# A change to a kernel

A Trainium2 kernel in Tile. Each change is traced through the code before it is run; then its result is given, and at the end why.

## The inputs

From the reference program:

~~~python
kernel_name = 'mk_macaron_d2_jaxref_r8_e0b0c8'
~~~

The reference program's inputs, by name, type and shape:

~~~text
L0_attn_x: float32 [4, 512, 128]
L0_attn_wq: float32 [128, 128]
L0_attn_wk: float32 [128, 128]
L0_attn_wv: float32 [128, 128]
L0_attn_out_w: float32 [128, 128]
L0_attn_out_b: float32 [128]
L0_ffn_q_node_w: float32 [15, 128]
L0_ffn_q_node_b: float32 [15]
L0_ffn_q_w1: float32 [16, 128, 64]
L0_ffn_q_b1: float32 [16, 64]
L0_ffn_q_w2: float32 [16, 64, 128]
L0_ffn_q_b2: float32 [16, 128]
L0_ffn_k_node_w: float32 [15, 128]
L0_ffn_k_node_b: float32 [15]
L0_ffn_k_w1: float32 [16, 128, 64]
L0_ffn_k_b1: float32 [16, 64]
L0_ffn_k_w2: float32 [16, 64, 128]
L0_ffn_k_b2: float32 [16, 128]
L0_ffn_v_node_w: float32 [15, 128]
L0_ffn_v_node_b: float32 [15]
L0_ffn_v_w1: float32 [16, 128, 64]
L0_ffn_v_b1: float32 [16, 64]
L0_ffn_v_w2: float32 [16, 64, 128]
L0_ffn_v_b2: float32 [16, 128]
L1_attn_norm_w: float32 [128]
L1_attn_W_in: float32 [128, 512]
L1_attn_conv_w: float32 [256, 4]
L1_attn_conv_b: float32 [256]
L1_attn_W_x: float32 [256, 96]
L1_attn_W_dt: float32 [64, 256]
L1_attn_b_dt: float32 [256]
L1_attn_A_log: float32 [256, 16]
L1_attn_D: float32 [256]
L1_attn_W_out: float32 [256, 128]
L1_ffn_gate_w: float32 [8, 128]
L1_ffn_gate_bias: float32 [8]
L1_ffn_w1: float32 [8, 256, 128]
L1_ffn_w2: float32 [8, 128, 256]
L1_ffn_w3: float32 [8, 256, 128]
L1_ffn_sw1: float32 [256, 128]
L1_ffn_sw2: float32 [128, 256]
L1_ffn_sw3: float32 [256, 128]
~~~

## The kernel

This version passes the check below.

~~~python
from contextlib import ExitStack
import ml_dtypes
import numpy as np
import concourse.bacc as bacc
import concourse.bass as bass
import concourse.tile as tile
from concourse import mybir
from concourse._compat import with_exitstack
from concourse.bass import ts
from concourse.bass_utils import run_bass_kernel_spmd
F32 = mybir.dt.float32
F32R = mybir.dt.float32r
BF16 = mybir.dt.bfloat16
I32 = mybir.dt.int32
AF = mybir.ActivationFunctionType
ALU = mybir.AluOpType
AX = mybir.AxisListType
P = 128
B, S, D = 4, 512, 128
NT = S // P
EPS = 1e-5
LEAVES, LEAF_W, DEPTH = 16, 64, 4
NODES = LEAVES - 1
NCH = LEAVES * LEAF_W // P
TREES = 3
ALL_LEAVES = TREES * LEAVES
CONST_ROW = TREES * NODES
ONES_ROW = ALL_LEAVES
LEAF_LO = 64
OFF = 2.0**100
K2 = 15
HEADS, HD = 16, 8
HALF = HEADS // 2
FAR = 2.0**100
R_BIAS, R_HH, R_LH, R_HL, R_MAX = 0, 24, 56, 88, 120
EXPERTS, INTER = 8, 256
NST, RANK = 16, 64
DIN = 256
CH = P // NST
@with_exitstack
def macaron(ctx: ExitStack, tc: tile.TileContext, t: dict, stages: int = 6):
    nc = tc.nc
    const = ctx.enter_context(tc.tile_pool(name="const", bufs=1))
    wp = ctx.enter_context(tc.tile_pool(name="work", bufs=1))
    pmm = ctx.enter_context(tc.tile_pool(name="pmm", bufs=6, space=bass.MemoryType.PSUM))
    pac = ctx.enter_context(tc.tile_pool(name="pac", bufs=2, space=bass.MemoryType.PSUM))
    def mm_tile():
        return pmm.tile([P, S], F32, tag="mm", name="mm")
    def ac_tile():
        return pac.tile([P, S], F32, tag="ac", name="ac")
    def tiny(shape, tag, bufs=2, dtype=F32):
        return wp.tile(shape, dtype, tag=tag, name=tag, bufs=bufs)
    def k2(name, dtype=F32):
        return wp.tile([P, S], dtype, tag="k2", name=name, bufs=K2)
    def k4(name, shape=(2, S), dtype=F32):
        return wp.tile([P, *shape], dtype, tag="k4", name=name, bufs=6)
    def k8(name, shape, dtype=F32):
        return wp.tile([P, *shape], dtype, tag="k8", name=name, bufs=5)
    def w4(name, shape=(2, S), dtype=F32R):
        return wp.tile([P, *shape], dtype, tag="w4", name=name, bufs=8)
    def w4s(name, shape=(2, S), dtype=F32R):
        return wp.tile([P, *shape], dtype, tag="w4s", name=name, bufs=4)
    def load(name, engine, dtype=F32):
        src = t[name]
        dst = const.tile(list(src.shape), dtype, tag=f"c_{name}", name=f"c_{name}")
        engine.dma_start(out=dst, in_=src)
        return dst
    def move(out, in_):
        nc.sync.dma_start(out=out.bitcast(F32), in_=in_.bitcast(F32))
    def flat(a):
        return a if len(a.shape) == 2 else a.rearrange("p a b -> p (a b)")
    def split(hi, lo, src, by=None):
        nc.scalar.copy(hi, src)
        (by or nc.gpsimd).tensor_sub(lo, src, hi)
    def load_split(name, src, shape, alloc_hi, alloc_lo, engine, by=None):
        raw = k4("stage", shape)
        engine.dma_start(out=raw, in_=src)
        split(alloc_hi, alloc_lo, raw, by)
    def const_split(name, engine):
        src = t[name]
        hi = const.tile(list(src.shape), F32R, tag=f"h_{name}", name=f"h_{name}")
        lo = const.tile(list(src.shape), F32R, tag=f"l_{name}", name=f"l_{name}")
        load_split(name, src, list(src.shape)[1:], hi, lo, engine)
        return hi, lo
    def mm3(ps, lhs, rhs, start=True, stop=True):
        (lh, ll), (rh, rl) = lhs, rhs
        nc.tensor.matmul(ps, lhsT=lh, rhs=rl, start=start, stop=False)
        nc.tensor.matmul(ps, lhsT=ll, rhs=rh, start=False, stop=False)
        nc.tensor.matmul(ps, lhsT=lh, rhs=rh, start=False, stop=stop)
    x = []
    for b in range(B):
        xb = const.tile([P, NT, D], F32, tag=f"x{b}", name=f"x{b}")
        x.append(xb)
    nc.sync.dma_start(out=x[0], in_=t["x"][0].rearrange("(n p) d -> p n d", p=P))
    ident = load("ident", nc.scalar)
    small = load("small", nc.scalar)
    nodes = const_split("nodes", nc.scalar)
    leafpath = load("leafpath", nc.scalar, BF16)
    path = load("path", nc.scalar, BF16)
    at = {}
    col = 0
    for name, n in SMALL:
        at[name] = small[:, col : col + n]
        col += n
    b1 = tiny([TREES * NCH, P], "b1", 1)
    nc.scalar.dma_start(out=b1, in_=t["fff_b1"])
    for k in range(3):
        part = tiny([TREES * NCH, P], f"b1_{k}", 1, BF16)
        nc.vector.tensor_copy(part, b1)
        nc.scalar.dma_start(out=path[ONES_ROW + k : ONES_ROW + k + 1, :, :], in_=part)
        if k < 2:
            nc.vector.tensor_sub(b1, b1, part)
    fw1, fw2 = [], []
    for k in range(TREES):
        for lst, n, shape in ((fw1, "fff_w1", [NCH * P]), (fw2, "fff_w2", [NCH, D])):
            weight = w4s if k == 2 else w4
            hi, lo = weight(f"{n}_{k}h", shape), weight(f"{n}_{k}l", shape)
            load_split(n, t[f"{n}_{k}"], shape, hi, lo, nc.sync, nc.vector if k == 0 else None)
            lst.append((hi, lo))
        if k == 0:
            for b in range(1, B):
                nc.sync.dma_start(out=x[b], in_=t["x"][b].rearrange("(n p) d -> p n d", p=P))
    raw = k4("stage", [TREES, D])
    nc.sync.dma_start(out=raw, in_=t["fff_b2"])
    fb2 = const.tile([P, TREES, D], F32R, tag="fb2", name="fb2")
    nc.scalar.copy(fb2, raw)
    nc.vector.tensor_sub(fb2[LEAF_LO:], raw[LEAF_LO:], fb2[LEAF_LO:])
    rope = load("rope", nc.gpsimd)
    aw = [const_split(f"attn_w{k}", nc.gpsimd) for k in range(5)]
    out_w = load("out_w", nc.gpsimd)
    out_b = load("out_b", nc.gpsimd)
    later = load("later", nc.gpsimd, BF16)
    later_t = load("later_t", nc.gpsimd, BF16)
    ident_h = load("ident_h", nc.gpsimd, BF16)
    gate_w = const_split("gate_w", nc.gpsimd)
    lower = load("lower", nc.gpsimd)
    w_in = const_split("w_in", nc.gpsimd)
    w_x = load("w_x", nc.gpsimd)
    w_dt = load("w_dt", nc.gpsimd)
    w_out = load("w_out", nc.gpsimd)
    gather = load("gather", nc.gpsimd)
    bc = load("bc", nc.gpsimd)
    spread_r = const.tile([P, CH, P], F32R, tag="spread_r", name="spread_r")
    raw = k4("stage", [CH, P])
    nc.gpsimd.dma_start(out=raw, in_=t["spread"])
    nc.scalar.copy(spread_r, raw)
    def inverse_root(out, in_, eps):
        shape = list(out.shape)
        v, y, s = tiny(shape, "ir_v"), tiny(shape, "ir_y"), tiny(shape, "ir_s")
        nc.vector.tensor_scalar_add(v, in_, eps)
        nc.vector.tensor_scalar(
            y.bitcast(I32), v.bitcast(I32), -0.5, float(0x5F3759DF), ALU.mult, ALU.add
        )
        for k in range(3):
            nc.vector.tensor_mul(s, y, y)
            nc.vector.scalar_tensor_tensor(s, s, -0.5, v, ALU.mult, ALU.mult)
            nc.vector.scalar_tensor_tensor(out if k == 2 else y, s, 1.5, y, ALU.add, ALU.mult)
    def stats(b):
        st = tiny([P, NT, 6], "bn")
        mv = tiny([P, NT, 2], "mv")
        for i in range(NT):
            nc.vector.bn_stats(st[:, i, :], x[b][:, i, :])
        for i in range(NT):
            nc.vector.bn_aggr(mv[:, i, :], st[:, i, :])
        rstd = tiny([P, NT], "rstd")
        inverse_root(rstd, mv[:, :, 1], EPS)
        return mv, rstd
    def layer_norm(b, mv, rstd):
        ln = k2("ln")
        for i in range(NT):
            nc.gpsimd.tensor_scalar(
                ln[:, ts(i, P)], x[b][:, i, :], mv[:, i, 0:1], rstd[:, i : i + 1], ALU.subtract, ALU.mult
            )
        return ln
    def transposed(src):
        ps = mm_tile()
        for i in range(NT):
            nc.tensor.transpose(ps[:, ts(i, P)], src[:, ts(i, P)], ident)
        return ps
    def features(src, scale=None):
        ps = transposed(src)
        hi = wp.tile([P, S], F32R, tag="xh", name="xh", bufs=2)
        lo = wp.tile([P, S], F32R, tag="xl", name="xl", bufs=2)
        if scale is None:
            nc.scalar.copy(hi, ps)
            nc.vector.tensor_sub(lo, ps, hi)
        else:
            nc.scalar.mul(hi, ps, scale)
            nc.vector.scalar_tensor_tensor(lo, ps, scale, hi, ALU.mult, ALU.subtract)
        return hi, lo
    def tree_layer(b):
        mv, rstd = stats(b)
        xn = features(layer_norm(b, mv, rstd))
        ps = mm_tile()
        mm3(ps, nodes, xn)
        bits = wp.tile([P, S], BF16, tag="bits", name="bits", bufs=2)
        nc.vector.tensor_scalar(bits, ps, at["node_b"], 0.0, ALU.add, ALU.is_ge)
        ps = mm_tile()
        nc.tensor.matmul(ps, lhsT=leafpath, rhs=bits, start=True, stop=True)
        miss = wp.tile([P, S], BF16, tag="miss", name="miss", bufs=2)
        nc.vector.tensor_scalar(miss, ps, 0.0, None, ALU.not_equal)
        sel = wp.tile([P, S], F32R, tag="sel", name="sel", bufs=1)
        nc.vector.tensor_scalar(sel, ps, 0.0, None, ALU.is_equal)
        qk = []
        v = None
        for k in range(TREES):
            acc = ac_tile()
            for c in range(NCH):
                ps = mm_tile()
                mm3(ps, [m[:, ts(c, P)] for m in fw1[k]], xn, stop=False)
                nc.tensor.matmul(ps, lhsT=path[:, k * NCH + c, :], rhs=miss, start=False, stop=True)
                h = k2("hh", F32R), k2("hl", F32R)
                nc.scalar.activation(h[0], ps, AF.Relu)
                nc.vector.scalar_tensor_tensor(h[1], ps, 0.0, h[0], ALU.max, ALU.subtract)
                mm3(acc, [m[:, c, :] for m in fw2[k]], h, start=(c == 0), stop=False)
            nc.tensor.matmul(acc, lhsT=fb2[:, k, :], rhs=sel, start=False, stop=True)
            if k < 2:
                hi = k2("qkh", F32R)
                lo = k2("qkl", F32R)
                scale = D**-0.5 if k == 0 else 1.0
                nc.scalar.mul(hi, acc, scale)
                nc.vector.scalar_tensor_tensor(lo, acc, scale, hi, ALU.mult, ALU.subtract)
                qk.append((hi, lo))
            else:
                vf, v = k2("vf"), k2("v")
                nc.scalar.copy(vf, acc)
                nc.vector.tensor_copy(v, transposed(vf))
        out = ac_tile()
        den, nmx = tiny([P, NT], "den"), tiny([P, NT], "nmx")
        for i in range(NT):
            ps = mm_tile()
            mm3(ps, [m[:, ts(i, P)] for m in qk[0]], qk[1])
            nc.vector.tensor_reduce(nmx[:, i : i + 1], ps, AX.X, ALU.max, negate=True)
            p = k2("p")
            nc.scalar.activation(
                p, ps, AF.Exp, bias=nmx[:, i : i + 1], accum_out=den[:, i : i + 1]
            )
            pt = k2("pT")
            (nc.vector.tensor_copy if i % 2 else nc.scalar.copy)(pt, transposed(p))
            for j in range(NT):
                nc.tensor.matmul(
                    out[:, ts(i, P)],
                    lhsT=pt[:, ts(j, P)],
                    rhs=v[:, ts(j, P)],
                    start=(j == 0),
                    stop=(j == NT - 1),
                )
            half = tiny([P, 1], "half")
            nc.vector.reciprocal(half, den[:, i : i + 1])
            nc.vector.tensor_scalar_mul(half, half, 0.5)
            nc.vector.scalar_tensor_tensor(
                x[b][:, i, :], out[:, ts(i, P)], half, x[b][:, i, :], ALU.mult, ALU.add
            )
    def head_consts():
        qs, ks = [], []
        for n, lst, name in ((4, qs, "q_bias"), (2, ks, "k_bias")):
            for u in range(n):
                stack = k4("stack", dtype=F32R)
                nc.gpsimd.memset(stack.bitcast(F32), 1.0)
                for g in range(2):
                    raw = k2("bias")
                    nc.sync.dma_start(out=raw[:R_HH], in_=t[name][u % 2, g])
                    nc.scalar.copy(stack[:R_HH, g, :], raw[:R_HH])
                lst.append(stack)
        vv = k8("vv", (NT, HEADS, 32))
        nc.gpsimd.memset(vv, 0.0)
        nc.gpsimd.memset(vv[:, :, :, HD : HD + 1], 1.0)
        return qs, ks, vv
    def head_layer(b, consts):
        all_qs, ks, vv = consts
        mv, rstd = stats(b)
        xn = features(layer_norm(b, mv, rstd))
        nc.gpsimd.tensor_add(x[b], x[b], out_b.unsqueeze(1).to_broadcast([P, NT, D]))
        parts = []
        for k in range(2):
            r = [k2("rot"), k2("rot")]
            for m in range(2):
                ps = mm_tile()
                mm3(ps, aw[2 * k + m], xn)
                nc.vector.tensor_mul(r[m], ps, rope[:, m, :])
            nc.gpsimd.tensor_add(r[0], r[0], r[1])
            scale = HD**-0.5 if k == 0 else 1.0
            hi, lo = k2("rh", F32R), k2("rl", F32R)
            nc.scalar.mul(hi, r[0], scale)
            nc.vector.scalar_tensor_tensor(lo, r[0], scale, hi, ALU.mult, ALU.subtract)
            parts.append((hi, lo))
        (qh, ql), (kh, kl) = parts
        ps = mm_tile()
        for i in range(NT):
            mm3(ps[:, ts(i, P)], [m[:, ts(i, P)] for m in xn], aw[4])
        nc.scalar.copy(
            vv[:, :, :, :HD], ps.rearrange("p (n h d) -> p n h d", n=NT, h=HEADS)
        )
        o = k2("o")
        for u in range(2):
            qs = all_qs[b % 2 * 2 + u]
            half = slice(u * 64, u * 64 + 64)
            for row, q, k in ((R_HH, qh, kh), (R_LH, ql, kh), (R_HL, qh, kl)):
                move(ks[u][row : row + 32], k[half])
                move(qs[row : row + 32], q[half])
            km = []
            for g in range(2):
                m = k8("km", (4, S), F32R)
                for j in range(4):
                    nc.gpsimd.tensor_scalar(
                        m[:, j, :], ks[u][:, g, :], at["head"][:, j : j + 1], None, ALU.mult
                    )
                km.append(m)
            nmx = tiny([P, NT, HALF], "hmax")
            for g in range(2):
                for i in range(NT):
                    kw = (i + 1) * P
                    each = (4, 2, 1, 1)[i]
                    for j0 in range(0, 4, each):
                        view = mm_tile()[:, : each * kw].rearrange("p (h k) -> p h k", h=each)
                        for n in range(each):
                            nc.tensor.matmul(
                                view[:, n, :],
                                lhsT=qs[:R_MAX, g, ts(i, P)],
                                rhs=km[g][:R_MAX, j0 + n, :kw],
                                start=True,
                                stop=False,
                            )
                            nc.tensor.matmul(
                                view[:, n, i * P :], lhsT=ident_h, rhs=later, start=False, stop=True
                            )
                        out = nmx.rearrange("p n (j g) -> p n j g", g=2)[:, i, j0 : j0 + each, g]
                        nc.vector.tensor_reduce(out, view, AX.X, ALU.max, negate=True)
            ps = ac_tile()
            for i in range(NT):
                nc.tensor.transpose(ps[:HALF, ts(i, P)], nmx[:, i, :], ident)
            mh, ml = k2("mh", F32R), k2("ml", F32R)
            nc.scalar.copy(mh[:HALF], ps[:HALF])
            nc.vector.tensor_sub(ml[:HALF], ps[:HALF], mh[:HALF])
            move(qs[R_MAX : R_MAX + 4], mh[:HALF])
            move(qs[R_MAX + 4 :], ml[:HALF])
            for g in range(2):
                acc = ac_tile()
                for kt in range(NT):
                    n = S - kt * P
                    prob = []
                    each = (1, 1, 2, 4)[kt]
                    for j0 in range(0, 4, each):
                        view = mm_tile()[:, : each * n].rearrange("p (h k) -> p h k", h=each)
                        for j in range(each):
                            nc.tensor.matmul(
                                view[:, j, :],
                                lhsT=km[g][:, j0 + j, ts(kt, P)],
                                rhs=qs[:, g, kt * P :],
                                start=True,
                                stop=False,
                            )
                            nc.tensor.matmul(
                                view[:, j, :P], lhsT=ident_h, rhs=later_t, start=False, stop=True
                            )
                        pt = k2("pt")[:, : each * n].rearrange("p (h k) -> p h k", h=each)
                        nc.scalar.activation(pt, view, AF.Exp)
                        prob += [pt[:, j, :] for j in range(each)]
                    for j in range(4):
                        h = u * HALF + 2 * j + g
                        nc.tensor.matmul(
                            acc[32 * j : 32 * j + 32, kt * P :],
                            lhsT=vv[:, kt, h, :],
                            rhs=prob[j],
                            start=(kt == 0),
                            stop=(kt == NT - 1),
                        )
                mixed = k2("mixed")
                nc.scalar.copy(mixed, acc)
                ps = transposed(mixed).rearrange("p (n j c) -> p n j c", n=NT, j=4)
                rden = tiny([P, NT, 4], "rden")
                nc.vector.reciprocal(rden, ps[:, :, :, HD])
                view = o.rearrange("p (n u j g d) -> p n u j g d", n=NT, u=2, j=4, g=2)
                nc.vector.tensor_mul(
                    view[:, :, u, :, g, :],
                    ps[:, :, :, :HD],
                    rden.unsqueeze(3).to_broadcast([P, NT, 4, HD]),
                )
        oT = k2("oT")
        nc.scalar.copy(oT, transposed(o))
        ps = ac_tile()
        for i in range(NT):
            nc.tensor.matmul(ps[:, ts(i, P)], lhsT=oT[:, ts(i, P)], rhs=out_w, start=True, stop=True)
        nc.vector.tensor_add(flat(x[b]), flat(x[b]), ps)
    def split_experts():
        for e in range(0, EXPERTS + 1, 2):
            n = min(2, EXPERTS + 1 - e)
            hi, lo = k8("moe_h", [2, 2 * INTER], F32R), k8("moe_l", [2, 2 * INTER], F32R)
            load_split(
                "moe", t["moe_w13"][:, e : e + n, :], [n, 2 * INTER], hi[:, :n], lo[:, :n], nc.sync
            )
            for k, part in enumerate((hi, lo)):
                move(t["moe_parts"][:, k, e : e + n, :], part[:, :n])
    def expert_seconds():
        w2 = []
        for k in range(3):
            n = 2 if k == 2 else 8
            w = tiny([P, n, D], "moe_w2", 1) if k == 2 else k8("moe_w2", [n, D])
            nc.sync.dma_start(out=w, in_=t["moe_w2"][:, 8 * k : 8 * k + n, :])
            w2 += [w[:, c, :] for c in range(n)]
        return w2
    def expert_firsts(e):
        n = min(2, EXPERTS + 1 - e)
        parts = []
        for k in range(2):
            w = w4s("moe_w13", (2, 2 * INTER))
            move(w[:, :n], t["moe_parts"][:, k, e : e + n, :])
            parts.append(w)
        return [[w[:, k, :] for w in parts] for k in range(n)]
    def expert_layer(b, w2, last):
        mv, rstd = stats(b)
        xn = features(layer_norm(b, mv, rstd))
        E = EXPERTS
        ps = ac_tile()
        mm3(ps[:E], gate_w, xn)
        lgT = k2("lgT")
        nc.scalar.copy(lgT[:E], ps[:E])
        ps = ac_tile()
        for i in range(NT):
            nc.tensor.transpose(ps[:, ts(i, E)], lgT[:E, ts(i, P)], ident[:E, :E])
        lg = ps[:, : NT * E].rearrange("p (n e) -> p n e", e=E)
        def g(name, shape):
            return tiny([P, *shape], f"g_{name}", 1)
        top, tot = g("top", [NT]), g("tot", [NT])
        ex, sc, bi, rank = (g(n, [NT, E]) for n in ("ex", "sc", "bi", "rank"))
        comb = tiny([P, NT, E], "comb")
        gt, eq = g("gt", [NT, E, E]), g("eq", [NT, E, E])
        def over(a):
            return a.unsqueeze(2).to_broadcast([P, NT, E])
        nc.vector.tensor_reduce(top, lg, AX.X, ALU.max)
        nc.vector.tensor_sub(ex, lg, over(top))
        nc.scalar.activation(ex, ex, AF.Exp)
        nc.vector.tensor_reduce(tot, ex, AX.X, ALU.add)
        nc.vector.reciprocal(tot, tot)
        nc.vector.tensor_mul(sc, ex, over(tot))
        nc.vector.tensor_add(bi, sc, at["gate_b"].unsqueeze(1).to_broadcast([P, NT, E]))
        other = bi.unsqueeze(2).to_broadcast([P, NT, E, E])
        own = bi.unsqueeze(3).to_broadcast([P, NT, E, E])
        nc.vector.tensor_tensor(gt, other, own, ALU.is_gt)
        nc.vector.tensor_tensor(eq, other, own, ALU.is_equal)
        nc.vector.tensor_mul(eq, eq, lower.unsqueeze(1).to_broadcast([P, NT, E, E]))
        nc.vector.tensor_add(gt, gt, eq)
        nc.vector.tensor_reduce(rank, gt, AX.X, ALU.add)
        nc.vector.tensor_scalar(rank, rank, 1.5, 0.25, ALU.is_lt, ALU.mult)
        nc.vector.tensor_mul(comb, rank, sc)
        w13 = []
        for e in range(E + 1):
            if e % 2 == 0:
                w13 += expert_firsts(e)
            h = []
            for c in range(2):
                ps1, ps3 = mm_tile(), mm_tile()
                mm3(ps1, [m[:, ts(c, P)] for m in w13[e]], xn)
                mm3(ps3, [m[:, ts(2 + c, P)] for m in w13[e]], xn)
                u = k2("u")
                nc.scalar.activation(u, ps1, AF.Tanh, scale=0.5)
                nc.vector.scalar_tensor_tensor(u, u, 1.0, ps1, ALU.add, ALU.mult)
                nc.vector.tensor_mul(u, u, ps3)
                h.append(u)
            acc = ac_tile()
            for i in range(NT):
                for c in range(2):
                    nc.tensor.matmul(
                        acc[:, ts(i, P)],
                        lhsT=h[c][:, ts(i, P)],
                        rhs=w2[e * 2 + c],
                        start=(c == 0),
                        stop=(c == 1),
                    )
            if e < E:
                y = k2("y")
                nc.vector.tensor_mul(
                    y.rearrange("p (n d) -> p n d", n=NT),
                    acc.rearrange("p (n d) -> p n d", n=NT),
                    comb[:, :, e : e + 1].to_broadcast([P, NT, D]),
                )
                nc.gpsimd.tensor_add(flat(x[b]), flat(x[b]), y)
            else:
                nc.vector.scalar_tensor_tensor(
                    flat(x[b]), acc, 0.25, flat(x[b]), ALU.mult, ALU.add
                )
        if last:
            store(b)
    def state_consts():
        A = const.tile([P, 2 * NST], F32, tag="A", name="A")
        nc.scalar.activation(A, at["A_log"], AF.Exp)
        nc.vector.tensor_scalar_mul(A, A, -1.0)
        taps = const.tile([P, 10], F32, tag="taps", name="taps")
        nc.vector.tensor_scalar_mul(taps, at["conv"], 0.5)
        nc.vector.tensor_scalar_mul(w_out, w_out, 0.5)
        return A, taps
    def state_layer(b, consts):
        A, taps = consts
        mv, rstd = stats(b)
        rms = tiny([P, NT], "rms")
        nc.vector.tensor_mul(rms, rstd, rstd)
        nc.vector.tensor_mul(rms, rms, mv[:, :, 1])
        inverse_root(rms, rms, EPS)
        ln = layer_norm(b, mv, rstd)
        nc.gpsimd.tensor_add(flat(x[b]), flat(x[b]), ln)
        hid = k2("hid")
        for i in range(NT):
            nc.gpsimd.tensor_scalar(
                hid[:, ts(i, P)], ln[:, ts(i, P)], rms[:, i : i + 1], None, ALU.mult
            )
        xn = features(hid, at["norm_w"])
        xs, sz, conv = (w4(n, dtype=F32) for n in ("xs", "sz", "conv"))
        for c in range(2):
            ps = mm_tile()
            mm3(ps, [m[:, ts(c, P)] for m in w_in], xn)
            tap = taps[:, c * 4 : c * 4 + 4]
            cv = conv[:, c, :]
            nc.vector.tensor_scalar(cv, ps, tap[:, 3:4], taps[:, 8 + c : 9 + c], ALU.mult, ALU.add)
            for k in range(1, 4):
                nc.vector.scalar_tensor_tensor(
                    cv[:, k:], ps[:, : S - k], tap[:, 3 - k : 4 - k], cv[:, k:], ALU.mult, ALU.add
                )
        nc.scalar.activation(xs, conv, AF.Tanh)
        nc.vector.scalar_tensor_tensor(xs, xs, 1.0, conv, ALU.add, ALU.mult)
        for c in range(2):
            ps = mm_tile()
            mm3(ps, [m[:, ts(2 + c, P)] for m in w_in], xn)
            nc.scalar.activation(sz[:, c, :], ps, AF.Tanh, scale=0.5)
            nc.vector.scalar_tensor_tensor(sz[:, c, :], sz[:, c, :], 1.0, ps, ALU.add, ALU.mult)
        ps = mm_tile()
        for c in range(2):
            nc.tensor.matmul(ps, lhsT=w_x[:, c, :], rhs=xs[:, c, :], start=(c == 0), stop=(c == 1))
        xd = k2("xd")
        nc.scalar.copy(xd, ps)
        bcs = w4("bcs", dtype=F32)
        for k in range(2):
            ps = mm_tile()
            nc.tensor.matmul(ps, lhsT=bc[:, k, :], rhs=xd, start=True, stop=True)
            nc.scalar.copy(bcs[:, k, :], ps)
        e, u, pos, dt = (w4(n, dtype=F32) for n in ("e", "u", "pos", "dt"))
        for c in range(2):
            ps = mm_tile()
            nc.tensor.matmul(ps, lhsT=w_dt[:, ts(c, P)], rhs=xd, start=True, stop=True)
            b_dt = at["b_dt"][:, c : c + 1]
            nc.scalar.activation(e[:, c, :], ps, AF.Abs, bias=b_dt)
            nc.vector.tensor_scalar(pos[:, c, :], ps, b_dt, 0.0, ALU.add, ALU.max)
        nc.scalar.activation(e, e, AF.Exp, scale=-1.0)
        nc.vector.tensor_scalar_add(u, e, 1.0)
        nc.scalar.activation(dt, u, AF.Ln)
        nc.vector.scalar_tensor_tensor(u, u, 1.0, e, ALU.subtract, ALU.subtract)
        nc.gpsimd.tensor_sub(pos, pos, u)
        nc.vector.tensor_add(dt, dt, pos)
        dtx = e
        nc.gpsimd.tensor_mul(dtx, dt, xs)
        stacks = []
        for c in range(2):
            stack = k8("stack", (2, 2, S), F32R)
            for m, src in enumerate((dt, dtx)):
                lo = k2("lo", dtype=F32R)
                for k, half in enumerate((slice(0, 64), slice(64, P))):
                    nc.scalar.copy(stack[half, m, k, :], src[half, c, :])
                    nc.gpsimd.tensor_sub(lo[half], src[half, c, :], stack[half, m, k, :])
                move(stack[64:, m, 0, :], lo[:64])
                move(stack[:64, m, 1, :], lo[64:])
            stacks.append(stack)
        ps_y = []
        for c in range(2):
            acc = ac_tile()
            for a in range(4):
                hcs = []
                for g in range(4):
                    tl = 4 * g + a
                    k = c * NST + tl
                    ps = [mm_tile(), mm_tile()]
                    for m in range(2):
                        nc.tensor.matmul(
                            ps[m],
                            lhsT=spread_r[:, tl % CH, :],
                            rhs=stacks[c][:, m, tl // CH, :],
                            start=True,
                            stop=True,
                        )
                    dA, dBx, hs = k2("dA"), k2("dBx"), k2("hs")
                    nc.scalar.activation(dA, ps[0], AF.Exp, scale=A[:, k : k + 1])
                    nc.vector.tensor_mul(dBx, ps[1], bcs[:, 0, :])
                    nc.vector.tensor_tensor_scan(hs, dA, dBx, 0.0, ALU.mult, ALU.add)
                    nc.gpsimd.tensor_mul(hs, hs, bcs[:, 1, :])
                    hcs.append(hs)
                for g in range(4):
                    nc.tensor.matmul(
                        acc[32 * g : 32 * g + 32, :],
                        lhsT=gather[:, a, :],
                        rhs=hcs[g],
                        start=(a == 0),
                        stop=(a == 3),
                    )
            ps_y.append(acc)
            nc.vector.scalar_tensor_tensor(
                xs[:, c, :], xs[:, c, :], at["D"][:, c : c + 1], acc, ALU.mult, ALU.add
            )
            nc.gpsimd.tensor_mul(xs[:, c, :], xs[:, c, :], sz[:, c, :])
        ps = ac_tile()
        for i in range(NT):
            for c in range(2):
                nc.tensor.matmul(
                    ps[:, ts(i, P)],
                    lhsT=xs[:, c, ts(i, P)],
                    rhs=w_out[:, c, :],
                    start=(c == 0),
                    stop=(c == 1),
                )
        nc.vector.tensor_add(flat(x[b]), flat(x[b]), ps)
    def store(b):
        nc.sync.dma_start(out=t["out"][b].rearrange("(n p) d -> p n d", p=P), in_=x[b])
    def each(f, *args):
        for b in range(B):
            f(b, *args)
    w2 = None
    for layer in range(stages):
        if layer in (0, 2):
            each(tree_layer)
        elif layer == 1:
            split_experts()
            each(head_layer, head_consts())
        elif layer == 3:
            w2 = expert_seconds()
            each(expert_layer, w2, False)
        elif layer == 4:
            each(state_layer, state_consts())
        else:
            each(expert_layer, w2, True)
    if stages < 6:
        each(store)
SMALL = [
    ("node_b", 1),
    ("gate_b", EXPERTS),
    ("norm_w", 1),
    ("head", 4),
    ("conv", 10),
    ("b_dt", 2),
    ("A_log", 2 * NST),
    ("D", 2),
]
def _head_rows():
    rows = []
    for u in range(2):
        for j in range(4):
            for d in range(HD):
                for g in range(2):
                    rows.append((u * HALF + 2 * j + g) * HD + d)
    return np.array(rows)
def _rounded(v):
    m, e = np.frexp(np.asarray(v, np.float64))
    return np.ldexp(np.rint(m * 4096) / 4096, e)
def _constants():
    f = np.float32
    path = np.zeros((P, TREES * NCH, P), f)
    leafpath = np.zeros((P, P), f)
    leafpath[CONST_ROW, ALL_LEAVES:LEAF_LO] = 1.0
    leafpath[CONST_ROW, LEAF_LO + ALL_LEAVES :] = 1.0
    for k in range(TREES):
        for leaf in range(LEAVES):
            node = 0
            n, cols = k * NCH + leaf // 2, slice(leaf % 2 * LEAF_W, (leaf % 2 + 1) * LEAF_W)
            path[k * LEAVES + leaf, n, cols] = -OFF
            for d in range(DEPTH):
                right = leaf >> (DEPTH - 1 - d) & 1
                for base in (0, LEAF_LO):
                    leafpath[k * NODES + node, base + k * LEAVES + leaf] += -1.0 if right else 1.0
                    leafpath[CONST_ROW, base + k * LEAVES + leaf] += right
                node = 2 * node + 1 + right
    rows = _head_rows()
    half = D // 2
    freqs = f(1.0) / f(10000.0) ** (np.arange(half, dtype=f) / f(half))
    ang = freqs[:, None] * np.arange(S, dtype=f)[None, :]
    sin, cos = np.sin(ang), np.cos(ang)
    rope = np.stack([np.concatenate([cos, cos]), np.concatenate([-sin, sin])], axis=1)[rows]
    pos = np.arange(S, dtype=np.float64)
    q_bias = np.zeros((2, 2, R_HH, S), np.float64)
    k_bias = np.zeros((2, 2, R_HH, S), np.float64)
    for c in range(6):
        k_bias[:, :, 4 * c : 4 * c + 4] = pos if c in (0, 3) else 1.0
    for h in range(HEADS):
        u, j, g = h // HALF, h % HALF // 2, h % 2
        slope = np.float64(f(2.0 ** (-8.0 * (h + 1) / HEADS)))
        up = _rounded(slope)
        for c, part in ((0, up), (3, slope - up)):
            q_bias[u, g, 4 * c + j] = part
            lost = -part * pos
            q_bias[u, g, 4 * (c + 1) + j] = _rounded(lost)
            q_bias[u, g, 4 * (c + 2) + j] = lost - _rounded(lost)
    row = np.arange(P)
    of_row = np.where((row < R_HH) | (row >= R_MAX), row % 4, (row - R_HH) % 32 // HD)
    head = (of_row[:, None] == np.arange(4)).astype(f)
    k_after_q = np.triu(np.full((P, P), -FAR, f), 1)
    lower = np.tril(np.ones((EXPERTS, EXPERTS), f), -1)
    spread = np.zeros((P, CH, P), f)
    gather = np.zeros((P, 4, 32), f)
    bc = np.zeros((P, 2, P), f)
    for p in range(P):
        for tl in range(CH):
            for base in (0, 64):
                spread[base + tl * CH + p // NST, tl, p] = 1.0
        for a in range(4):
            gather[p, a, a * CH + p // NST] = 1.0
        for k in range(2):
            bc[RANK + k * NST + p % NST, k, p] = 1.0
    return {
        "ident": np.eye(P, dtype=f),
        "ident_h": np.eye(P, dtype=ml_dtypes.bfloat16),
        "path": path.astype(ml_dtypes.bfloat16),
        "leafpath": leafpath.astype(ml_dtypes.bfloat16),
        "rope": rope.astype(f),
        "q_bias": q_bias.astype(f),
        "k_bias": k_bias.astype(f),
        "later": k_after_q.astype(ml_dtypes.bfloat16),
        "later_t": k_after_q.T.astype(ml_dtypes.bfloat16),
        "lower": np.broadcast_to(lower, (P, EXPERTS, EXPERTS)),
        "spread": spread,
        "gather": gather,
        "bc": bc,
    }, head
def _arrays(a):
    f = np.float32
    def padded(m, rows, cols):
        out = np.zeros((rows, cols), f)
        out[: m.shape[0], : m.shape[1]] = m
        return out
    def by_chunk(v):
        return v.reshape(-1, P, *v.shape[1:]).swapaxes(0, 1)
    arrays, head = _constants()
    arrays["x"] = a["L0_attn_x"]
    fff = {n: [a[f"L0_ffn_{k}_{n}"] for k in "qkv"] for n in ("node_w", "node_b", "w1", "b1", "w2", "b2")}
    arrays["nodes"] = padded(np.concatenate(fff["node_w"]).T, P, P)
    fb2 = np.zeros((P, TREES, D), f)
    for k in range(TREES):
        arrays[f"fff_w1_{k}"] = fff["w1"][k].transpose(1, 0, 2).reshape(D, LEAVES * LEAF_W)
        arrays[f"fff_w2_{k}"] = by_chunk(fff["w2"][k].reshape(LEAVES * LEAF_W, D))
        for base in (0, LEAF_LO):
            fb2[base + k * LEAVES : base + (k + 1) * LEAVES, k] = fff["b2"][k]
    arrays["fff_b2"] = fb2
    arrays["fff_b1"] = np.concatenate([v.reshape(-1, P) for v in fff["b1"]])
    rows = _head_rows()
    for k, n in enumerate(("wq", "wk")):
        w = a[f"L0_attn_{n}"]
        arrays[f"attn_w{2 * k}"] = w[rows].T
        arrays[f"attn_w{2 * k + 1}"] = w[(rows + D // 2) % D].T
    arrays["attn_w4"] = a["L0_attn_wv"].T
    arrays["out_w"] = a["L0_attn_out_w"].T
    arrays["out_b"] = np.broadcast_to(a["L0_attn_out_b"], (P, D))
    arrays["gate_w"] = a["L1_ffn_gate_w"].T
    w13 = [np.concatenate([a[f"L1_ffn_w{n}"], a[f"L1_ffn_sw{n}"][None]]) for n in "13"]
    arrays["moe_w13"] = np.concatenate(w13, axis=1).transpose(2, 0, 1)
    w2 = np.concatenate([a["L1_ffn_w2"], a["L1_ffn_sw2"][None]])
    arrays["moe_w2"] = by_chunk(w2.transpose(0, 2, 1).reshape(-1, D))
    arrays["w_in"] = a["L1_attn_W_in"]
    arrays["w_x"] = by_chunk(padded(a["L1_attn_W_x"], DIN, P))
    arrays["w_dt"] = padded(a["L1_attn_W_dt"], P, DIN)
    arrays["w_out"] = by_chunk(a["L1_attn_W_out"])
    parts = {
        "node_b": padded(np.concatenate(fff["node_b"])[:, None], P, 1),
        "gate_b": np.broadcast_to(a["L1_ffn_gate_bias"], (P, EXPERTS)),
        "norm_w": a["L1_attn_norm_w"][:, None],
        "head": head,
        "conv": np.concatenate(
            [by_chunk(a["L1_attn_conv_w"]).reshape(P, -1), by_chunk(a["L1_attn_conv_b"])], axis=1
        ),
        "b_dt": by_chunk(a["L1_attn_b_dt"]),
        "A_log": by_chunk(a["L1_attn_A_log"].reshape(-1)),
        "D": by_chunk(a["L1_attn_D"]),
    }
    assert all(parts[n].shape == (P, k) for n, k in SMALL)
    arrays["small"] = np.concatenate([parts[n] for n, _ in SMALL], axis=1)
    return {n: np.ascontiguousarray(v) for n, v in arrays.items()}
def build(arrays, stages=6):
    nc = bacc.Bacc("TRN2", target_bir_lowering=False, num_devices=1)
    t = {
        n: nc.dram_tensor(f"in_{n}", v.shape, mybir.dt.from_np(v.dtype), kind="ExternalInput").ap()
        for n, v in arrays.items()
    }
    t["moe_parts"] = nc.dram_tensor("moe_parts", (P, 2, EXPERTS + 1, 2 * INTER), F32R).ap()
    t["out"] = nc.dram_tensor("out", (B, S, D), F32, kind="ExternalOutput").ap()
    with tile.TileContext(nc) as tc:
        macaron(tc, t, stages)
    return nc
def kernel(**inputs):
    arrays = _arrays({n: np.asarray(v) for n, v in inputs.items()})
    nc = build(arrays)
    r = run_bass_kernel_spmd(nc, [{f"in_{n}": v for n, v in arrays.items()}], core_ids=[0])
    return r.results[0]["out"]
~~~

## The check

Each version is built for the chip and then run in the instruction-level simulator with its race detector on. The run must end, and the outputs must be finite and agree with the reference within bounds. A version can fail by a data race, a semaphore race, a deadlock, NaN or inf, wrong values, a read of memory that it has not written, or a refusal by the build. The simulator fills memory that was never written with NaN and refuses most reads of bytes that still belong to an earlier tile. Tile gives a tile its slot at its first write; tiles of one tag take their slots in the order in which the code first writes them, while other ready work may be reordered; a deadlock over slots is found when the kernel is built.

## Change 1, to the kernel above

~~~diff
--- before.py
+++ after.py
@@ -162,14 +162,15 @@
             nc.vector.bn_stats(st[:, i, :], x[b][:, i, :])
         for i in range(NT):
             nc.vector.bn_aggr(mv[:, i, :], st[:, i, :])
-        rstd = tiny([P, NT], "rstd")
+        rstd, shift = tiny([P, NT], "rstd"), tiny([P, NT], "shift")
         inverse_root(rstd, mv[:, :, 1], EPS)
-        return mv, rstd
-    def layer_norm(b, mv, rstd):
+        nc.vector.scalar_tensor_tensor(shift, mv[:, :, 0], -1.0, rstd, ALU.mult, ALU.mult)
+        return mv[:, :, 1], rstd, shift
+    def layer_norm(b, rstd, shift):
         ln = k2("ln")
         for i in range(NT):
             nc.gpsimd.tensor_scalar(
-                ln[:, ts(i, P)], x[b][:, i, :], mv[:, i, 0:1], rstd[:, i : i + 1], ALU.subtract, ALU.mult
+                ln[:, ts(i, P)], x[b][:, i, :], rstd[:, i : i + 1], shift[:, i : i + 1], ALU.mult, ALU.add
             )
         return ln
     def transposed(src):
@@ -189,8 +190,8 @@
             nc.vector.scalar_tensor_tensor(lo, ps, scale, hi, ALU.mult, ALU.subtract)
         return hi, lo
     def tree_layer(b):
-        mv, rstd = stats(b)
-        xn = features(layer_norm(b, mv, rstd))
+        var, rstd, shift = stats(b)
+        xn = features(layer_norm(b, rstd, shift))
         ps = mm_tile()
         mm3(ps, nodes, xn)
         bits = wp.tile([P, S], BF16, tag="bits", name="bits", bufs=2)
@@ -266,10 +267,19 @@
         nc.gpsimd.memset(vv, 0.0)
         nc.gpsimd.memset(vv[:, :, :, HD : HD + 1], 1.0)
         return qs, ks, vv
+    def drop_later(ps, mask):
+        n = ps.shape[1]
+        nc.tensor.matmul(
+            ps,
+            lhsT=ident_h,
+            rhs=mask.unsqueeze(1).to_broadcast([P, n, P]),
+            start=False,
+            stop=True,
+        )
     def head_layer(b, consts):
         all_qs, ks, vv = consts
-        mv, rstd = stats(b)
-        xn = features(layer_norm(b, mv, rstd))
+        var, rstd, shift = stats(b)
+        xn = features(layer_norm(b, rstd, shift))
         nc.gpsimd.tensor_add(x[b], x[b], out_b.unsqueeze(1).to_broadcast([P, NT, D]))
         parts = []
         for k in range(2):
@@ -303,7 +313,7 @@
                 m = k8("km", (4, S), F32R)
                 for j in range(4):
                     nc.gpsimd.tensor_scalar(
-                        m[:, j, :], ks[u][:, g, :], at["head"][:, j : j + 1], None, ALU.mult
+                        m[:, j, :], ks[u][:, g, :], at["head"][:, j : j + 1], 0.0, ALU.mult, ALU.add
                     )
                 km.append(m)
             nmx = tiny([P, NT, HALF], "hmax")
@@ -318,12 +328,10 @@
                                 view[:, n, :],
                                 lhsT=qs[:R_MAX, g, ts(i, P)],
                                 rhs=km[g][:R_MAX, j0 + n, :kw],
-                                start=True,
+                                start=(n == 0),
                                 stop=False,
                             )
-                            nc.tensor.matmul(
-                                view[:, n, i * P :], lhsT=ident_h, rhs=later, start=False, stop=True
-                            )
+                        drop_later(view[:, :, i * P :], later)
                         out = nmx.rearrange("p n (j g) -> p n j g", g=2)[:, i, j0 : j0 + each, g]
                         nc.vector.tensor_reduce(out, view, AX.X, ALU.max, negate=True)
             ps = ac_tile()
@@ -347,12 +355,10 @@
                                 view[:, j, :],
                                 lhsT=km[g][:, j0 + j, ts(kt, P)],
                                 rhs=qs[:, g, kt * P :],
-                                start=True,
+                                start=(j == 0),
                                 stop=False,
                             )
-                            nc.tensor.matmul(
-                                view[:, j, :P], lhsT=ident_h, rhs=later_t, start=False, stop=True
-                            )
+                        drop_later(view[:, :, :P], later_t)
                         pt = k2("pt")[:, : each * n].rearrange("p (h k) -> p h k", h=each)
                         nc.scalar.activation(pt, view, AF.Exp)
                         prob += [pt[:, j, :] for j in range(each)]
@@ -408,8 +414,8 @@
             parts.append(w)
         return [[w[:, k, :] for w in parts] for k in range(n)]
     def expert_layer(b, w2, last):
-        mv, rstd = stats(b)
-        xn = features(layer_norm(b, mv, rstd))
+        var, rstd, shift = stats(b)
+        xn = features(layer_norm(b, rstd, shift))
         E = EXPERTS
         ps = ac_tile()
         mm3(ps[:E], gate_w, xn)
@@ -491,17 +497,17 @@
         return A, taps
     def state_layer(b, consts):
         A, taps = consts
-        mv, rstd = stats(b)
+        var, rstd, shift = stats(b)
         rms = tiny([P, NT], "rms")
         nc.vector.tensor_mul(rms, rstd, rstd)
-        nc.vector.tensor_mul(rms, rms, mv[:, :, 1])
+        nc.vector.tensor_mul(rms, rms, var)
         inverse_root(rms, rms, EPS)
-        ln = layer_norm(b, mv, rstd)
+        ln = layer_norm(b, rstd, shift)
         nc.gpsimd.tensor_add(flat(x[b]), flat(x[b]), ln)
         hid = k2("hid")
         for i in range(NT):
             nc.gpsimd.tensor_scalar(
-                hid[:, ts(i, P)], ln[:, ts(i, P)], rms[:, i : i + 1], None, ALU.mult
+                hid[:, ts(i, P)], ln[:, ts(i, P)], rms[:, i : i + 1], 0.0, ALU.mult, ALU.add
             )
         xn = features(hid, at["norm_w"])
         xs, sz, conv = (w4(n, dtype=F32) for n in ("xs", "sz", "conv"))
~~~

### Trace

1. Hunks in order.
- `stats`: new tag `"shift"` ([P, NT], 2 buffers), one added VectorE op, and the return becomes `mv[:, :, 1], rstd, shift`.
- `layer_norm`: GpSimd op pair becomes mult, add with scalars `rstd` and `shift`.
- `tree_layer`, `head_layer`, `expert_layer`: unpack three values.
- New helper `drop_later`: one bf16 matmul over all heads of a bank, rhs a step-0 broadcast of the mask.
- `km`: scalar2 `None` becomes `0.0` with `ALU.add`.
- Max pass: `start=(n == 0)`, one mask matmul after the loop, on an "mm" PSUM bank.
- Prob pass: `start=(j == 0)`, one mask matmul with `later_t`.
- `state_layer`: uses `var`, and `hid` gains `0.0`, `ALU.add`.

2. `shift` arithmetic. `scalar_tensor_tensor(shift, mv[:, :, 0], -1.0, rstd, ALU.mult, ALU.mult)` gives (mean × -1) × rstd. The norm is then x·rstd + shift = x·rstd − mean·rstd = (x − mean)·rstd. Index 0 of `mv` is the mean in the old code (`mv[:, i, 0:1]` was subtracted) and index 1 the variance. Both inputs are SBUF tiles starting at partition 0, so they share a quadrant. `rstd` is written by the last step of `inverse_root` (`out if k == 2`) before `shift` reads it; Tile records that dependency between the two VectorE instructions. The values agree with the old ones up to fp32 rounding.

3. Does cancellation matter? The subtraction now follows the multiply, so its rounding is about 2^-24 of |mean·rstd| or |x·rstd|. The mean over 128 features would have to be many standard deviations from zero for this to be noticed. The tree's `is_ge` and the top-2 rank are discontinuous, so a near tie could flip, but the matmul splits and the approximate inverse root already perturb at a similar scale. Input distributions are not printed; the risk is small and not zero.

4. Every user of `stats`. Four layers unpack three values, and four call `layer_norm(b, rstd, shift)`. `mv` survives by name nowhere outside `stats`; `state_layer` reads `var`, which is `mv[:, :, 1]`, shape [P, NT], matching `rms`. Slots of `rstd`, `shift` and `mv`: two each, one per call. Batch b+2's first write waits for batch b's readers, which are earlier in the code and do not need batch b+2. No cycle arises.

5. Space. Work, in bytes per partition: k2 30720, k4 24576, k8 40960, w4 32768, w4s 16384, together 145408. xh/xl 8192, bits/miss 4096, sel 2048 bring 159744. x 8192 brings 167936. ident, small (256), nodes, leafpath, path: 512+256+1024+256+6144 = 8192, giving 176128. fb2 1536, rope 4096, attention weights 5120, out_w and out_b 1024, three bf16 masks 768, gate 64, lower 256, w_in 4096, w_x, w_dt and w_out 3072, gather 512, bc 1024, spread 4096 are 25664, giving 201792. A and taps 192, b1 family 1280, moe_w2 tail 1024 give 204288. The remaining small tags come to about 4032, so 208320. The growth is 2 × 32 = 64 bytes. The Trainium skill's SBUF page puts usable space at about 208 KiB, 212992 bytes, so roughly 4.6 KB stays free. It fits.

6. GpSimd operands. `layer_norm` had two [P,1] fp32 pointer scalars and still does. `km` and `hid` now pair a pointer with an immediate 0.0; x·m + 0.0 changes only the sign of a zero. All operands are SBUF, so GpSimd's lack of PSUM access is not touched. `km` output remains F32R of unchanged values.

7. Max pass, first trip i=0: kw=128, each=4, j0=0 only. `view` is 4 × 128 = 512 columns, one whole bank. n=0 matmul has start=True and writes columns 0–127; n=1 has start=False on 128–255; n=2 on 256–383; n=3 on 384–511. Question: do heads 1–3 accumulate onto the previous tile's data? The Trainium skill's PSUM page says a `first_mm` matmul clears the bits of the whole 2 KiB bank on each quadrant it writes, and a matmul without it overwrites where the bit is clear. lhsT `qs[:R_MAX, g, ts(i, P)]` has 128 columns, so output covers all four quadrants. Bits set by head 0 belong to columns 0–127 only. Heads 1–3 land on clear bits and overwrite: disjoint columns, the documented idiom for groups sharing a bank.

8. Middle trip i=1: kw=256, each=2, j0=0 and 2. Each j0 takes a fresh `mm_tile()` and n restarts at 0, so each bank has its own start. Head 0 uses columns 0–255, head 1 columns 256–511. i=2 (kw=384) and i=3 (kw=512) have each=1, so every matmul starts. TensorE matmuls run in program order, so start precedes the others.

9. The mask matmul. `drop_later(view[:, :, i * P :], later)`: shape [128, each, kw − i·128] = [128, each, 128]. `n = ps.shape[1]` is each. rhs is `later` [P,128] broadcast to [P, each, 128] with step 0, at most 512 moving columns, which is the limit; output at most 512 columns in one bank. For i=1 it writes columns 128–255 and 384–511, exactly the diagonal blocks the removed code wrote at `view[:, n, i * P :]`. All those columns carry set bits from the scores, so -2^100 is added, once per element. A strided output sets bits only on the columns it addresses and none are stray. `later` and `ident_h` are both bf16 as before, and `unsqueeze(1).to_broadcast` is already applied to const tiles such as `lower`.

10. Stop flags: the last write has stop=True on only the diagonal columns. The skill says `last_mm` has no observable effect on hardware. The VectorE reduce reads the whole view after the mask matmul, through Tile's tracked dependency on the tile.

11. Prob pass, each=(1,1,2,4), n=512, 384, 256, 128. kt=3: four heads × 128 columns; j=0 starts, j=1..3 overwrite clear bits, mask on `view[:, :, :P]` covers all 512. kt=2: 2 × 256, mask on columns 0–127 and 256–383. kt=0 and 1: one head, start each. lhsT `km[g][:, j0 + j, ts(kt, P)]` has 128 columns, all quadrants. `AF.Exp` follows by data dependency. The inner variable `each` stays local to `head_layer` as before, and `n` in `drop_later` shadows nothing.

12. Tile's view of the sharing: each bank's first write is the starting matmul, so the slot is taken there, and the later start=False writes are on the same engine. No removed instruction carried a wait needed elsewhere; the removed mask matmuls were TensorE neighbours only.

13. Weighing. No certain fault was found. The riskiest new access is the start=False first write of heads 1–3, closed by `start=(n == 0)` on a full 128-partition output in the same bank, with disjoint columns. Residual risks are a builder objection to the broadcast moving operand and a rounding flip in routing. The forecast is that it should pass.

Verdict before the run: it passes the check (chance of passing: 90 in 100).

### Result

The version passed the check.

## Why change 1 passed

A near version produced NaN or inf:

~~~text
NonfiniteError: dt.float32@mm_2352_set:[[512, 128], [1, 512]]_acted has 6 nonfinite elements, 0.0091552734375%
~~~

From that version to this one:

~~~diff
--- before.py
+++ after.py
@@ -268,4 +268,13 @@
         nc.gpsimd.memset(vv[:, :, :, HD : HD + 1], 1.0)
         return qs, ks, vv
+    def drop_later(ps, mask):
+        n = ps.shape[1]
+        nc.tensor.matmul(
+            ps,
+            lhsT=ident_h,
+            rhs=mask.unsqueeze(1).to_broadcast([P, n, P]),
+            start=False,
+            stop=True,
+        )
     def head_layer(b, consts):
         all_qs, ks, vv = consts
@@ -320,10 +329,8 @@
                                 lhsT=qs[:R_MAX, g, ts(i, P)],
                                 rhs=km[g][:R_MAX, j0 + n, :kw],
-                                start=True,
+                                start=(n == 0),
                                 stop=False,
                             )
-                            nc.tensor.matmul(
-                                view[:, n, i * P :], lhsT=ident_h, rhs=later, start=False, stop=True
-                            )
+                        drop_later(view[:, :, i * P :], later)
                         out = nmx.rearrange("p n (j g) -> p n j g", g=2)[:, i, j0 : j0 + each, g]
                         nc.vector.tensor_reduce(out, view, AX.X, ALU.max, negate=True)
@@ -349,18 +356,10 @@
                                 lhsT=km[g][:, j0 + j, ts(kt, P)],
                                 rhs=qs[:, g, kt * P :],
-                                start=True,
-                                stop=True,
+                                start=(j == 0),
+                                stop=False,
                             )
+                        drop_later(view[:, :, :P], later_t)
                         pt = k2("pt")[:, : each * n].rearrange("p (h k) -> p h k", h=each)
                         nc.scalar.activation(pt, view, AF.Exp)
-                        nc.gpsimd.affine_select(
-                            out=pt[:, :, :P],
-                            in_=pt[:, :, :P],
-                            pattern=[[0, each], [1, P]],
-                            compare_op=ALU.is_ge,
-                            fill=0.0,
-                            base=0,
-                            channel_multiplier=-1,
-                        )
                         prob += [pt[:, j, :] for j in range(each)]
                     for j in range(4):
~~~

The easiest break is the probability pass, because `nmx` is a maximum over causal keys only. `nc.scalar.activation(pt, view, AF.Exp)` must never see an unmasked later key. Here `drop_later(view[:, :, :P], later_t)` adds -2^100 to those entries first, so Exp gives 0. The data dependency on `view` orders the mask before Exp.

The near version had no mask matmul in that pass. It ran Exp first and zeroed `pt` afterwards with `affine_select`. The message counts 6 nonfinite elements, 0.0091552734375% of 128 × 512 = 65536, in an activated `mm` tile.

The likely source is head 0, with ALiBi slope 2^-0.5 ≈ 0.7071. A key 127 positions later gains 89.8, above the fp32 exp limit of about 88.7. Distances 125, 126 and 127 hold 3 + 2 + 1 = 6 pairs in a diagonal block; the query-key content also counts, so the match is likely, not proved. The finiteness rule comes from the check and the message: zeroing afterwards is too late.

Sharing the start also holds. By the skill's PSUM page, `start=(j == 0)` clears the bank's bits in all four quadrants. Later heads overwrite disjoint columns, and the mask then adds once.

On a chip. No chip run of this version is shown, and a pass in the simulator leaves that open.

The trace in hindsight. Step 11 decided it, with step 7: the mask covers the diagonal block's columns before Exp, and heads without start land on clear bits. One aside is false: step 11 says `n` in `drop_later` shadows nothing, but `macaron` itself binds `n`, as in `for name, n in SMALL:`; the local `n` hides it harmlessly. The space total recounts to 208320 bytes, 208384 with `shift`, leaving about 4,400 of about 212,800. Step 11 never asked what Exp would give on unmasked later keys, which is the near version's fault. Step 9 supported the broadcast operand by a VectorE use of `lower`, so its legality as a matmul operand was a guess; the build's acceptance settles that, and the pass settles step 3's rounding doubt within the check's bounds.

To carry over. When a causal mask is moved or merged around a softmax whose maximum covers only allowed keys, check that every disallowed score is masked before Exp; where heads share a PSUM bank with one start, check that their columns are disjoint and that the first matmul covers every quadrant that the later ones write.
